# A change to a kernel

A Trainium2 kernel in raw Bass. Each change is traced through the code before it is run; then its result is given, and at the end why.

## The inputs

From the reference program:

~~~python
kernel_name = 'mk_gnn_ffn_d1_gnn_r8_753b46'
~~~

The reference program's inputs, by name, type and shape:

~~~text
x: float32 [6250, 256]
src: int32 [200000]
dst: int32 [200000]
L0_gnn_W_l: float32 [256, 256]
L0_gnn_b_l: float32 [256]
L0_gnn_W_r: float32 [256, 256]
L0_gnn_ln_gamma: float32 [256]
L0_gnn_ln_beta: float32 [256]
L0_ffn_gate_w: float32 [256, 8]
L0_ffn_gate_b: float32 [8]
L0_ffn_w1: float32 [8, 256, 1024]
L0_ffn_b1: float32 [8, 1024]
L0_ffn_w2: float32 [8, 1024, 256]
L0_ffn_b2: float32 [8, 256]
~~~

## The kernel

This version passes the check below. Parts that the changes do not touch are left out, as marked.

~~~python
from contextlib import ExitStack
import concourse.bass as bass
from concourse import mybir
F32 = mybir.dt.float32
I32 = mybir.dt.int32
F16 = mybir.dt.float16
ALU = mybir.AluOpType
ACT = mybir.ActivationFunctionType
AX = mybir.AxisListType
P = 128
N, D = 6250, 256
E = 200000
X, F = 8, 1024
CAP = -(-5 * N // (4 * X))
EPS = 1e-5
NT = -(-N // P)
LAST = N - (NT - 1) * P
DK = D // P
# ... lines 19 to 25 left out
T = 8
assert T % 2 == 0
COLS = 6
BLOCK = P * COLS
SLOTS = 4
RUNS = -(-E // (BLOCK * SLOTS))
HEAVY = 2
HEAVY_BLOCKS = 2
HEAVY_RUNS = HEAVY * HEAVY_BLOCKS * (P // 8) // SLOTS
EARLY_RUNS = HEAVY_RUNS + (T - HEAVY) * (P // 8) // SLOTS
# ... lines 36 to 41 left out
CT = -(-E // (P * P))
NC = CT * P
GD = 8
NG = T * P // GD
TG = P // GD
GW = GD * NT
ROUNDS = -(-NG // P)
GP = NG // ROUNDS
# ... lines 50 to 53 left out
CNT = D + 1
# ... lines 55 to 63 left out
class Own:
    def __init__(self, eng, sem):
        self.eng, self.sem, self.n, self.off, self.per = eng, sem, 0, None, None
    def __call__(self, ins):
        ins.then_inc(self.sem, 1)
        self.n += 1
        return ins
    def wait(self):
        self.eng.wait_ge(self.sem, self.n if self.off is None else self.off + self.n)
    def wait_apart(self, passed):
        self.wait()
        self.eng.sem_inc(passed, 1)
# ... lines 76 to 80 left out
def groups(eng, body, own=None, per=0):
    with eng.Fori(0, PAIRS) as i:
        if own:
            own.enter(i, per)
        for b in range(2):
            body(i * (2 * G) + b * G, G, b, i * 2 + b)
    if own:
        own.leave(PAIRS)
    body(NT - 1, 1, 0, 2 * PAIRS)
class Ranges:
# ... lines 91 to 95 left out
    def __getitem__(self, k):
        lo, hi = self.regs[2 * k:2 * k + 2]
        return (self.eng.snap(lo, min_val=0, max_val=self.highest - 1),
                self.eng.snap(hi, min_val=1, max_val=self.highest))
# ... lines 100 to 105 left out
def staggered(eng, ahead, body, own=None, per=0):
# ... lines 107 to 115 left out
    t0, g = (PAIRS - 1) * 2 * G, 2 * (PAIRS - 1)
# ... lines 117 to 120 left out
def gnn_moe(nc, x, src, dst, w_l, b_l, w_r, gamma, beta, gate_w, gate_b, w1, b1, w2, b2, out):
    ctx = ExitStack()
    with ctx:
# ... lines 124 to 127 left out
        def sem(name):
            return ctx.enter_context(nc.semaphore(name))
# ... lines 130 to 133 left out
        chunk_table = nc.dram_tensor("chunk_table", (2 * NC,), F32).ap()
        four_table = nc.dram_tensor("four_table", (NG * 2,), I32).ap()
        range_table = nc.dram_tensor("range_table", (2 * SLOTS * PAD_RUNS,), I32).ap()
        rows_table = nc.dram_tensor("rows_table", (P, NT, D), F32).ap()
        res_table = nc.dram_tensor("res_table", (P, NT, D), F32).ap()
        rows_flat = sb("rows", [P, NT * ROW])
        rows = rows_flat[:, :].rearrange("p (t d) -> p t d", t=NT)
# ... lines 141 to 144 left out
        resid = res[:, :].rearrange("p (t d) -> p t d", t=NT)
        pieces = res[:, :].bitcast(F16).rearrange("p (t d) -> p t d", t=NT)
        sums_flat = sb("sums", [P, (NT + 1) * CNT])
        sums_from_one = sums_flat[:, :].rearrange("p (t d) -> p t d", t=NT + 1)
# ... lines 149 to 156 stand in the diff
        edge_cols = stage_flat[:, 0:2 * NC]
        lane_col, key_col = edge_cols[:, 0:NC], edge_cols[:, NC:2 * NC]
        pad_ix = stage_flat[0:PAD_P, 0:2 * PAD_N].bitcast(I32).rearrange("p (w n) -> p w n", w=2)
        onehot = sb("onehot", [P, COLS, P], F16)
# ... lines 161 to 164 left out
        group_edges = sb("group_edges", [P, 2, ROUNDS])
        group_span = sb("group_span", [P, 2, ROUNDS])
        four_span = sb("four_span", [P, ROUNDS, 2], I32)
        chunk_span = sb("chunk_span", [P, 2, CT])
        meta = sb("meta", [1, 4], I32)
# ... lines 170 to 201 left out
        small = routing[:, NT * X:].rearrange("p (k t) -> p k t", k=6)
        four_row = routing[0:1, 0:NG * 2].bitcast(I32)
# ... lines 204 to 210 stand in the diff
        b_l_sb = sums_flat[:, o:o + D]
        beta_sb = sums_flat[:, o + D:o + 2 * D]
        n8 = NT * X
        def route(k):
            return stage_flat[:, k * n8:(k + 1) * n8].rearrange(
                "p (t e) -> p t e", e=X)
        picked, score, descend, before, place = (route(k) for k in range(5))
# ... lines 218 to 244 left out
        x_in, consts_in, b1_in, table_filled = (sem(s) for s in (
            "x_in", "consts_in", "b1_in", "table_filled"))
        pe_passed, dve_passed = sem("pe_passed"), sem("dve_passed")
        pool_consts = sem("pool_consts")
        pool_step = sem("pool_step")
        dve_step = sem("dve_step")
        high_ready, pieces_ready = sem("high_ready"), sem("pieces_ready")
        xn_ready, xn_stored, stage_free, xs_ready, transposed0, xT_sb0, r_ps0, r_sb0, r_biased, b1T_ps, b1T_sb = (
            sem(s) for s in ("xn_ready", "xn_stored", "stage_free", "xs_ready", "transposed0", "xT_sb0", "r_ps0",
                             "r_sb0", "r_biased", "b1T_ps", "b1T_sb"))
        pads_set, padded, chunks_in, spans_found, spans_stored, spans_in, fours_found, fours_stored, fours_in = (
            sem(s) for s in ("pads_set", "padded", "chunks_in", "spans_found", "spans_stored", "spans_in", "fours_found",
                             "fours_stored", "fours_in"))
        fill_ready, rows_spilled, res_spilled, res_biased, ranges_ready, tail_xs = (sem(s) for s in (
            "fill_ready", "rows_spilled", "res_spilled", "res_biased", "ranges_ready", "tail_xs"))
        cols_ps, cols_sb,  counts_ps1, counts_taken, tile_summed, sums_taken = (
# ... lines 261 to 266 stand in the diff
            "ranges_saved", "ranges_back", "over_found", "over_ps", "again_ready"))
        hots_ready = [sem(f"hots_ready{r}") for r in range(SLOTS)]
        hots_used = [sem(f"hots_used{r}") for r in range(SLOTS)]
        empty_counts, back, sums_cleared, act_passed = (sem(s) for s in (
            "empty_counts", "back", "sums_cleared", "act_passed"))
        index_in = [sem(f"index_in{s}") for s in range(SLOTS)]
        gathered = [sem(f"gathered{s}") for s in range(SLOTS)]
        slot_claimed, block_done, onehot_ready, rel_ready, sum_ps, sum_added = (sem(s) for s in (
            "slot_claimed", "block_done", "onehot_ready", "rel_ready", "sum_ps", "sum_added"))
        sums_ready, mean_ready, xT_ps2, xT_sb2, f_ps, g_sb, x1_ready, x1_stored, x2_ready, gT_ps, gT_sb, gate_ps, gate_sb = (
            sem(s) for s in ("sums_ready", "mean_ready", "xT_ps2", "xT_sb2", "f_ps", "g_sb", "x1_ready", "x1_stored",
                             "x2_ready", "gT_ps", "gT_sb", "gate_ps", "gate_sb"))
        shifted, exped, picked_ready, counts_ps, slots_ready, dispatched = (sem(s) for s in (
            "shifted", "exped", "picked_ready", "counts_ps", "slots_ready", "dispatched"))
        weights_in = [sem(f"weights_in{b}") for b in range(2)]
        rows_in = [sem(f"rows_in{b}") for b in range(2)]
        in_normed, inT_ps, inT_sb, hid_ps, hid_sb, y_ps, y_taken, y_ready = (sem(s) for s in (
            "in_normed", "inT_ps", "inT_sb", "hid_ps", "hid_sb", "y_ps", "y_taken", "y_ready"))
        b1_set = sem("b1_set")
        scattered = [sem(f"scattered{b}") for b in range(2)]
        scatter_claimed, final_free, tail_cleared = (sem(s) for s in ("scatter_claimed", "final_free", "tail_cleared"))
# ... lines 288 to 290 left out
        def _(sp):
# ... lines 292 to 296 left out
            for w, at in enumerate((src_table, dst_table)):
                sp.dma_start(at[E:PADDED].rearrange("(p n) -> p n", p=PAD_P), pad_ix[:, w, :]).then_inc(padded, 16)
            sp.wait_ge(padded, 64)
            for at, of in ((dst_chunks, dst_table), (src_chunks, src_table)):
                sp.dma_start(at.bitcast(I32).rearrange("p (t e) -> p t e", t=CT),
                             of[0:NC * P].rearrange("(t p e) -> p t e", t=CT, p=P)).then_inc(chunks_in, 16)
            for c in range(6):
                sp.dma_start(rows[:, c * G:(c + 1) * G, 0:D],
                             x[c * G * P:(c + 1) * G * P, :].rearrange("(t p) d -> p t d", p=P)).then_inc(x_in, 16)
            sp.wait_ge(tail_cleared, 1)
            sp.dma_start(rows[0:LAST, NT - 1, 0:D], x[(NT - 1) * P:N, :]).then_inc(x_in, 16)
            sp.wait_ge(spans_found, 1)
# ... lines 309 to 323 stand in the diff
                    sp.dma_start(xn_table[bass.ds(t0 * P, G * P), :].rearrange("(t p) d -> p t d", p=P),
                                 pieces[:, bass.ds(t0, G), :]).then_inc(xn_stored, 16)
# ... lines 326 to 328 left out
                sp.sem_inc(stage_free, 1)
                sp.wait_ge(r_biased, t0 + nt)
                sp.dma_start(rows_table[:, bass.ds(t0, nt), :], rows[:, bass.ds(t0, nt), 0:D]).then_inc(rows_spilled, 16)
                sp.wait_ge(res_biased, t0 + nt)
                sp.dma_start(res_table[:, bass.ds(t0, nt), :], res_stage[:, b, 0:nt, :]).then_inc(res_spilled, 16)
# ... lines 334 to 339 stand in the diff
            all_runs = sp.value_load(meta[0:1, 2:3], min_val=1, max_val=PAD_RUNS)
            with sp.Fori(0, all_runs) as k:
                for s in range(SLOTS):
                    sp.wait_ge(block_done, k * SLOTS + s + 1)
                    for at, of in ((src_ix, src_table), (dst_ix, dst_table)):
                        sp.dma_start(at[:, s, :],
                                     of[bass.ds(run_of(nc, first_run, k) * (SLOTS * BLOCK) + s * BLOCK, BLOCK)
                                        ].rearrange("(p k) -> p k", k=COLS)).then_inc(index_in[s], 16)
            sp.wait_ge(block_done, all_runs * SLOTS + SLOTS)
            sp.sem_inc(sp_passed, 1)
# ... lines 350 to 352 left out
            blocks_again = sp.value_load(again[0:1, 1:2], min_val=1, max_val=SLOTS * RUNS)
            with sp.Fori(0, blocks_again) as j:
                sp.wait_ge(block_done, all_runs * SLOTS + SLOTS + j)
# ... lines 356 to 361 stand in the diff
                    sp.dma_start(out[bass.ds(t0 * P, G * P), :].rearrange("(t p) d -> p t d", p=P),
                                 rows[:, bass.ds(t0, G), 0:D]).then_inc(x1_stored, 16)
                else:
                    sp.dma_start(out[t0 * P:N, :], rows[0:LAST, t0, 0:D]).then_inc(x1_stored, 16)
            groups(sp, store_x1)
            def load_weights(e, b):
                sp.dma_start(w1_sb[b], w1[e, :, :].rearrange("(k p) f -> p k f", p=P)).then_inc(weights_in[b], 16)
                sp.dma_start(w2_sb[b], w2[e, :, :].rearrange("(k p) d -> p k d", p=P)).then_inc(weights_in[b], 16)
                sp.dma_start(b2_sb[b], b2[e, :].rearrange("(a d) -> a d", a=1).to_broadcast([P, D])
                             ).then_inc(weights_in[b], 16)
            def load_rows(e, b):
# ... lines 373 to 377 left out
                sp.dma_start(slot_rows[b][0:TOK_LAST, TOK_TILES - 1, :],
                             slot_table[bass.ds(first + full, TOK_LAST), :]).then_inc(rows_in[b], 16)
# ... lines 380 to 394 left out
        def _(pool):
            own = Own(pool, pool_step)
            nc.gpsimd.memset(rows[:, NT - 1, :], 0.0).then_inc(tail_cleared, 1)
# ... lines 398 to 400 left out
            nc.gpsimd.affine_select(out=ident[:, :], in_=ident[:, :], compare_op=ALU.not_equal, fill=1.0, base=0,
                                    pattern=[[-1, P]], channel_multiplier=1).then_inc(pool_consts, 1)
            nc.gpsimd.affine_select(out=upper[:, :], in_=ones[:, :], compare_op=ALU.is_ge, fill=0.0, base=0,
                                    pattern=[[1, P]], channel_multiplier=-1).then_inc(pool_consts, 1)
            own(nc.gpsimd.memset(ones16[:, :], 1.0))
            own(nc.gpsimd.memset(zeros16[:, :], 0.0))
            nc.gpsimd.iota(group_base[:, :], [[-GW, NG]], base=0, channel_multiplier=0,
                           allow_small_or_imprecise_dtypes=True).then_inc(pool_consts, 1)
            nc.gpsimd.iota(lane16[:, :], [[1, GW]], base=0, channel_multiplier=0,
                           allow_small_or_imprecise_dtypes=True).then_inc(pool_consts, 1)
            for w in range(2):
                nc.gpsimd.iota(group_edges[:, w, :], [[GD * GP, ROUNDS]], base=GD * w, channel_multiplier=GD,
                               allow_small_or_imprecise_dtypes=True).then_inc(pool_consts, 1)
            nc.gpsimd.iota(count_up, [[1, NC]], base=1, channel_multiplier=0,
                           allow_small_or_imprecise_dtypes=True).then_inc(pool_consts, 1)
            nc.gpsimd.iota(lane[:, :], [[1, P]], base=0, channel_multiplier=0,
                           allow_small_or_imprecise_dtypes=True).then_inc(pool_consts, 1)
            nc.gpsimd.iota(tile_base[:, :], [[P, NT]], base=0, channel_multiplier=0,
                           allow_small_or_imprecise_dtypes=True).then_inc(pool_consts, 1)
            nc.gpsimd.iota(token_ix[:, :], [[P, NT]], base=0, channel_multiplier=1).then_inc(pool_consts, 1)
# ... lines 421 to 423 left out
            def biases(t0, nt, b, g):
                pool.wait_ge(xs_ready, g + 1)
                v = rows[:, bass.ds(t0, nt), 0:D]
                nc.gpsimd.tensor_tensor(v, v, beta_sb[:, :].unsqueeze(1).to_broadcast([P, nt, D]),
                                        ALU.add).then_inc(r_biased, nt)
                pool.wait_ge(r_sb0, t0 + nt + 2)
                v = res_stage[:, b, 0:nt, :]
                nc.gpsimd.tensor_tensor(v, v, b_l_sb[:, :].unsqueeze(1).to_broadcast([P, nt, D]),
                                        ALU.add).then_inc(res_biased, nt)
# ... lines 433 to 440 left out
            with pool.Fori(0, all_runs) as k:
                for s in range(SLOTS):
                    pool.wait_ge(index_in[s], k * 32 + 32)
                    pool.sem_inc(slot_claimed, 1)
                    for c in range(COLS):
                        nc.gpsimd.indirect_dma_start(
                            gath[:, s, c, 0:2 * D], None, xn_table,
                            bass.IndirectOffsetOnAxis(ap=src_ix[:, s, c:c + 1], axis=0)).then_inc(gathered[s], 16)
            pool.wait_ge(again_ready, 1)
            blocks_again = pool.value_load(again[0:1, 1:2], min_val=1, max_val=SLOTS * RUNS)
            with pool.Fori(0, blocks_again) as j:
                pool.wait_ge(index_in[0], all_runs * 32 + j * 32 + 32)
                pool.sem_inc(slot_claimed, 1)
                for c in range(COLS):
                    nc.gpsimd.indirect_dma_start(
                        gath[:, 0, c, 0:2 * D], None, xn_table,
                        bass.IndirectOffsetOnAxis(ap=src_ix[:, 0, c:c + 1], axis=0)).then_inc(gathered[0], 16)
# ... lines 458 to 465 left out
            with pool.Fori(0, X // 2) as i:
                for b in range(2):
                    for m in range(TOK_TILES):
# ... lines 469 to 472 left out
                        pool.sem_inc(scatter_claimed, 1)
# ... lines 474 to 477 left out
                        pool.sem_inc(final_free, 1)
        @block.tensor
        def _(pe):
# ... lines 481 to 489 left out
            pe.wait_ge(pool_consts, 10)
# ... lines 491 to 508 left out
            for q in range(COL_COPIES):
# ... lines 510 to 513 left out
                for k in range(4 * q, min(4 * q + 4, 2 * CT)):
# ... lines 515 to 517 left out
            item = pe.alloc_register("pe_item")
            chunk = [pe.alloc_register(f"pe_chunk{r}") for r in range(SLOTS)]
            for r in chunk:
# ... lines 521 to 526 stand in the diff
            more_runs = pe.value_load(meta[0:1, 1:2], min_val=1, max_val=RUNS)
            group_fours = Ranges(pe, "pe_fours", TG // 2, NC // 4)
            block_tiles = Ranges(pe, "pe_tiles", SLOTS, NT)
# ... lines 530 to 550 left out
            def sum_block(s, k, tiles):
                pe.wait_ge(gathered[s], k * (16 * COLS) + 16 * COLS)
                pe.sem_inc(pe_passed, 1)
# ... lines 554 to 564 left out
            nc.tensor.matmul(pS[:, 0:CNT], zeros16[:, :], lane16[:, 0:CNT], start=True, stop=True).then_inc(sum_ps, 1)
            def two_tiles(i, blocks, first):
                for tb in range(2):
                    for q in range(TG):
# ... lines 569 to 572 left out
                        if q == 0:
                            pe.wait_ge(counts_taken, i * (2 * TG) + tb * TG + 2)
                            pe.wait_ge(sums_taken, i * 2 + tb + 1)
# ... lines 576 to 585 left out
            pe.wait_ge(sums_taken, T + 1)
# ... lines 587 to 594 left out
            all_runs = pe.value_load(meta[0:1, 2:3], min_val=1, max_val=PAD_RUNS)
            first_block = pe.value_load(again[0:1, 0:1], min_val=0, max_val=PAD_RUNS * SLOTS - 1)
            blocks_again = pe.value_load(again[0:1, 1:2], min_val=1, max_val=SLOTS * RUNS)
            one_block = Ranges(pe, "pe_again", 1, NT)
            with pe.Fori(0, blocks_again) as j:
                one_block.load(range_row, block_of(nc, first_block, j))
# ... lines 601 to 606 stand in the diff
                        pe.wait_ge(mean_ready, t0 + j + 1)
                        transpose_rows(pT[j % 2], stage[:, b, j, 0:D], P, xT_ps2)
                    if j > 0:
# ... lines 610 to 612 left out
                        for k in range(DK):
# ... lines 614 to 618 left out
            def gate2(t0, nt, b, g):
                for j in range(nt + 1):
# ... lines 621 to 624 left out
                    if j > 0:
                        pe.wait_ge(gT_sb, t0 + j + 2)
                        if j == 1:
                            pe.wait_ge(gate_sb, g + 1)
                        for k in range(DK):
# ... lines 630 to 636 stand in the diff
            nc.tensor.matmul(pR[0][:, 0:n8], upper[:, :], flat, start=True, stop=True).then_inc(counts_ps, 1)
            nc.tensor.matmul(pR[1][:, 0:n8], ones[:, :], flat, start=True, stop=True).then_inc(counts_ps, 1)
            def rows_of(m):
# ... lines 640 to 676 left out
        def _(act):
# ... lines 678 to 683 left out
            for free, n in ((res_free, 2), (tile_summed, 1), (sums_taken, 1), (g_sb, 2), (xT_sb0, 2), (r_sb0, 2), (xT_sb2, 2), (gT_sb, 2), (gate_sb, 1), (inT_sb, 2), (hid_sb, 2)):
                act.sem_inc(free, n)
            act.wait_ge(b1T_ps, 1)
            nc.scalar.copy(b1_sb[:, :], pG[:, 0:X * FK]).then_inc(b1T_sb, 1)
            def group0(t0, nt, b, g):
                act.wait_ge(xn_ready, t0 + nt)
                act.sem_inc(act_passed, 1)
# ... lines 691 to 703 left out
            act.sem_inc(r_ps0, 2)
            groups(act, group0)
            act.wait_ge(stage_free, 2 + 2 * PAIRS + 1)
            for q in range(COL_COPIES):
                act.wait_ge(cols_ps, q + 1)
                n = min(4, 2 * CT - 4 * q) * P
                nc.scalar.copy(edge_cols[:, 4 * q * P:4 * q * P + n], pT[q % 2][:, 0:n]).then_inc(cols_sb, 1)
            act.wait_ge(rows_spilled, 16 * (2 * PAIRS + 1))
            act.wait_ge(fill_ready, 1)
# ... lines 713 to 718 stand in the diff
            act.wait_ge(fill_ready, 1)
            full = X * CAP // P
            act.dma_start(slot_table[0:full * P, :].rearrange("(p t) d -> p t d", p=P),
                          fill[:, :].unsqueeze(1).to_broadcast([P, full, ROW])).then_inc(table_filled, 16)
            act.dma_start(slot_table[full * P:X * CAP, :], fill[0:X * CAP - full * P, :]).then_inc(table_filled, 16)
            with act.Fori(0, T // 2) as i:
                for tb in range(2):
# ... lines 726 to 733 left out
                    act.sem_inc(act_passed, 1)
# ... lines 735 to 739 left out
                    act.sem_inc(act_passed, 1)
                    at = sums_from_one[:, bass.ds(i * 2 + tb, 1), :].rearrange("p a d -> p (a d)")
                    nc.scalar.activation(at[:, D:CNT], pG[:, 0:1], ACT.Copy, scale=COUNT_SCALE)
                    nc.scalar.activation(at[:, 0:D], pD[:, 0:D], ACT.Copy, scale=COUNT_SCALE).then_inc(sums_taken, 1)
            act.wait_ge(tile_summed, T + 2)
# ... lines 745 to 752 stand in the diff
            act.sem_inc(f_ps, 2)
            act.sem_inc(gate_ps, 2)
            act.wait_ge(sums_ready, 1)
            def linear2(t0, nt, b, g):
                def mean(j):
                    nc.scalar.activation(stage[:, b, j, 0:D],
                                         sums[:, bass.ds(t0 + j, 1), 0:D].rearrange("p a d -> p (a d)"), ACT.Copy,
                                         scale=rdeg[:, bass.ds(t0 + j, 1)]).then_inc(mean_ready, 1)
                mean(0)
                for j in range(nt + 2):
# ... lines 763 to 768 left out
                    if j > 1:
                        act.wait_ge(f_ps, t0 + j + 1)
                        act.sem_inc(act_passed, 1)
                        nc.scalar.activation(resid[:, bass.ds(t0 + j - 2, 1), :].rearrange("p a d -> p (a d)"),
                                             pR[j % 2][:, 0:D], ACT.Gelu).then_inc(g_sb, 1)
            def gate2(t0, nt, b, g):
                for j in range(nt):
                    act.wait_ge(gT_ps, t0 + j + 1)
                    act.wait_ge(gate_ps, t0 + j + 1)
                    nc.scalar.copy(x2T[:, j % 2, :], pH[j % 2][:, 0:D]).then_inc(gT_sb, 1)
# ... lines 779 to 785 stand in the diff
            act.wait_ge(b1T_sb, 1)
            act.wait_ge(counts_ps, 2)
            act.sem_inc(hid_ps, 2)
            def input_tiles(tok0):
                for m in range(TOK_TILES):
                    n = P if m < TOK_TILES - 1 else TOK_LAST
                    act.wait_ge(inT_ps, tok0 + m + 1 + TOK_TILES)
                    nc.scalar.copy(inT[:, :, m * P:m * P + n],
                                   pT[m % 2][:, 0:D].rearrange("p (k c) -> p k c", k=DK)[:, :, 0:n]
                                   ).then_inc(inT_sb, 1)
            def two_experts(i, last):
                for b in range(2):
                    tok0 = i * (2 * TOK_TILES) + b * TOK_TILES
                    nc.scalar.copy(b1_now[:, b, :], b1_sb[:, bass.ds(i * (2 * FK) + b * FK, FK)]).then_inc(b1_set, 1)
# ... lines 800 to 815 left out
        def _(dve):
            own = Own(dve, dve_step)
            for free, n in ((stage_free, 2), (inT_ps, TOK_TILES), (block_done, SLOTS), (sum_added, 1), *((used, 4) for used in hots_used), (counts_taken, 2), (y_taken, 2), (y_ps, 1),
                            (final_free, 2)):
                dve.sem_inc(free, n)
# ... lines 821 to 838 left out
            def moments(views):
                dve.sem_inc(dve_passed, 1)
# ... lines 841 to 858 left out
            nc.vector.engine_nop().then_inc(spans_found, 1)
# ... lines 860 to 864 left out
            own(nc.vector.tensor_scalar(taken.bitcast(I32), src_chunks.bitcast(I32), 7, None, ALU.logical_shift_right))
            own.wait()
            own(nc.vector.tensor_copy(src_chunks, taken.bitcast(I32)))
# ... lines 868 to 953 stand in the diff
                rsqrt(nt)
                dve.wait_ge(stage_free, g + 1)
                for j in range(nt):
                    nc.vector.tensor_scalar(stage[:, b, j, 0:D], tile_rows(t0 + j), rs[:, j:j + 1], nmr[:, j:j + 1],
                                            ALU.mult, ALU.add).then_inc(xn_ready, 1)
                dve.wait_ge(xn_ready, t0 + nt)
                v = rows[:, bass.ds(t0, nt), 0:D]
                nc.vector.tensor_tensor(v, v, stage[:, b, 0:nt, 0:D], ALU.add).then_inc(xs_ready, 1)
                dve.wait_ge(high_ready, g + 1)
                dve.sem_inc(dve_passed, 1)
                nc.vector.scalar_tensor_tensor(pieces[:, bass.ds(t0, nt), D:2 * D], stage[:, b, 0:nt, 0:D], SCALE,
# ... lines 965 to 970 stand in the diff
            chunk = [dve.alloc_register(f"dve_chunk{r}") for r in range(SLOTS)]
            for r in chunk:
# ... lines 973 to 975 left out
            dve.reg_mov(summed, T)
            dve.wait_ge(fours_in, 16)
            dve.wait_ge(fill_ready, 1 + SLOTS)
            first_run = dve.value_load(meta[0:1, 0:1], min_val=0, max_val=RUNS - 1)
# ... lines 980 to 982 left out
            def one_hots(g, q):
                r = q % SLOTS
                with dve.Fori(*group_fours[q % (TG // 2)]) as n:
                    for h in range(4):
                        dve.reg_add(chunk[r], chunk[r], 1)
                        dve.wait_ge(hots_used[r], dve.snap(chunk[r]))
                        dve.sem_inc(dve_passed, 1)
# ... lines 990 to 994 left out
            def sum_block(s, k, tiles):
                dve.wait_ge(index_in[s], k * 32 + 32)
                dve.sem_inc(dve_passed, 1)
                with dve.Fori(*tiles) as t:
# ... lines 999 to 1003 left out
                    nc.vector.tensor_tensor(v, v, pS[:, 0:CNT], ALU.add).then_inc(sum_added, 1)
# ... lines 1005 to 1032 left out
            dve.wait_ge(sums_taken, T + 2)
            dve.wait_ge(lanes_kept, T)
# ... lines 1035 to 1053 left out
            nc.vector.engine_nop().then_inc(again_ready, 1)
            v = sums_flat[:, CNT:(T + 1) * CNT]
            dve.wait_ge(sum_added, dve.snap(item) + 1)
            dve.sem_inc(dve_passed, 1)
# ... lines 1058 to 1060 left out
            all_runs = dve.value_load(meta[0:1, 2:3], min_val=1, max_val=PAD_RUNS)
            first_block = dve.value_load(again[0:1, 0:1], min_val=0, max_val=PAD_RUNS * SLOTS - 1)
            blocks_again = dve.value_load(again[0:1, 1:2], min_val=1, max_val=SLOTS * RUNS)
# ... lines 1064 to 1066 left out
                sum_block(0, all_runs + j, one_block[0])
            dve.wait_ge(sum_added, dve.snap(item) + 1)
            dve.wait_ge(sum_ps, dve.snap(item) + 1)
# ... lines 1070 to 1076 stand in the diff
            own(nc.vector.reciprocal(rdeg[:, :], rdeg[:, :]))
            own.wait()
# ... lines 1079 to 1084 stand in the diff
                for j in range(nt):
                    own(nc.vector.scalar_tensor_tensor(stage[:, b, j, 0:D], tile_res(t0 + j), mv[:, j, 0:1],
                                                       gamma_sb, ALU.subtract, ALU.mult))
                own.wait()
                for j in range(nt):
                    own(nc.vector.scalar_tensor_tensor(tile_rows(t0 + j), stage[:, b, j, 0:D], rs[:, j:j + 1],
                                                       tile_rows(t0 + j), ALU.mult, ALU.add))
# ... lines 1092 to 1096 left out
                for j in range(nt):
                    nc.vector.tensor_scalar(stage[:, b, j, 0:D], tile_rows(t0 + j), rs[:, j:j + 1], nmr[:, j:j + 1],
                                            ALU.mult, ALU.add).then_inc(x2_ready, 1)
                nc.vector.engine_nop().then_inc(x1_ready, 1)
# ... lines 1101 to 1158 left out
            nc.vector.engine_nop().then_inc(slots_ready, 1)
            HUGE = 3.4028234e38
            def norm_rows(tok0, b, turn):
                dve.wait_ge(rows_in[b], turn)
                for m in range(TOK_TILES):
# ... lines 1164 to 1166 left out
                    nc.vector.tensor_scalar(normed[m][0:n, :], r[0:n, m, 0:D], r[0:n, m, RSTD:RSTD + 1],
                                            r[0:n, m, NMR:NMR + 1], ALU.mult, ALU.add).then_inc(in_normed, 1)
# ... lines 1169 to 1217 left out
~~~

## The check

Each version is built for the chip and then run in the instruction-level simulator with its race detector on. The run must end, and the outputs must be finite and agree with the reference within bounds. A version can fail by a data race, a semaphore race, a deadlock, NaN or inf, wrong values, a read of memory that it has not written, or a refusal by the build. The simulator fills memory that was never written with NaN and refuses most reads of bytes that still belong to an earlier tile.

## Change 1, to the kernel above

~~~diff
--- before.py
+++ after.py
@@ -149,8 +149,6 @@
         sums = sums_from_one[:, 1:NT + 1, :]
         gath_flat = sb("gath", [P, SLOTS * COLS * GROW // 2])
         gath = gath_flat[:, :].bitcast(F16).rearrange("p (s k d) -> p s k d", s=SLOTS, k=COLS)
-        chunk_ranges = gath_flat[:, 0:2 * NC].rearrange("p (q w t) -> p w t q", w=2, q=P)
-        reached = gath_flat[:, 2 * NC:3 * NC]
         res_stage = gath_flat[:, 0:2 * G * D].rearrange("p (b g d) -> p b g d", b=2, g=G)
         stage_flat = sb("stage", [P, 2 * G * ROW])
         stage = stage_flat[:, :].rearrange("p (b g d) -> p b g d", b=2, g=G)
@@ -204,7 +202,12 @@
         fill = sb("fill", [P, ROW])
         dst_chunks, src_chunks, dst_f, lane_f, key_f, count_up = (
             sums_flat[:, k * NC:(k + 1) * NC] for k in range(6))
+        SPARE = 6 * NC + DK * D + 2 * D
+        assert SPARE + 8 * RUNS <= (NT + 1) * CNT
         lane_key_f = sums_flat[:, 3 * NC:5 * NC]
+        block_f = sums_flat[0:1, SPARE:SPARE + 8 * RUNS]
+        ranges_flat, reached = sums_flat[:, 0:2 * NC], dst_f
+        chunk_ranges = ranges_flat.rearrange("p (q w t) -> p w t q", w=2, q=P)
         o = 6 * NC
         w_r_sb = sums_flat[:, o:o + DK * D].rearrange("p (k d) -> p k d", k=DK)
         o += DK * D
@@ -261,6 +264,7 @@
             sem(s) for s in ("cols_ps", "cols_sb",  "counts_ps1",
                              "counts_taken", "tile_summed", "sums_taken"))
         lanes_kept = sem("lanes_kept")
+        group_back, keys_made = sem("group_back"), sem("keys_made")
         sp_passed, ranges_found = sem("sp_passed"), sem("ranges_found")
         res_free, all_added, w_l_in = sem("res_free"), sem("all_added"), sem("w_l_in")
         ranges_saved, ranges_back, over_found, over_ps, again_ready = (sem(s) for s in (
@@ -309,15 +313,9 @@
             sp.dma_start(chunk_table.rearrange("(p w t) -> p w t", w=2, p=P), chunk_span[:, :, :]
                          ).then_inc(spans_stored, 16)
             sp.wait_ge(spans_stored, 16)
-            sp.dma_start(gath_flat[:, 0:2 * NC], chunk_table.rearrange("(a c) -> a c", a=1).to_broadcast([P, 2 * NC])
+            sp.wait_ge(keys_made, 1)
+            sp.dma_start(ranges_flat, chunk_table.rearrange("(a c) -> a c", a=1).to_broadcast([P, 2 * NC])
                          ).then_inc(spans_in, 16)
-            sp.wait_ge(fours_found, 1)
-            sp.dma_start(four_table.rearrange("(r p c) -> p r c", r=ROUNDS, p=GP), four_span[0:GP, :, :]
-                         ).then_inc(fours_stored, 16)
-            sp.wait_ge(fours_stored, 16)
-            sp.dma_start(four_row[:, :], four_table.rearrange("(a c) -> a c", a=1)).then_inc(fours_in, 16)
-            sp.wait_ge(ranges_found, 1)
-            sp.dma_start(range_table.rearrange("(a c) -> a c", a=1), range_row).then_inc(ranges_saved, 16)
             def store_xn(t0, nt, b, g):
                 sp.wait_ge(pieces_ready, t0 + nt)
                 if nt == G:
@@ -334,6 +332,13 @@
                 sp.wait_ge(res_spilled, g * 16 + 16)
                 sp.sem_inc(res_free, 1)
             groups(sp, store_xn)
+            sp.wait_ge(fours_found, 1)
+            sp.dma_start(four_table.rearrange("(r p c) -> p r c", r=ROUNDS, p=GP), four_span[0:GP, :, :]
+                         ).then_inc(fours_stored, 16)
+            sp.wait_ge(fours_stored, 16)
+            sp.dma_start(four_row[:, :], four_table.rearrange("(a c) -> a c", a=1)).then_inc(fours_in, 16)
+            sp.wait_ge(ranges_found, 1)
+            sp.dma_start(range_table.rearrange("(a c) -> a c", a=1), range_row).then_inc(ranges_saved, 16)
             sp.wait_ge(ranges_saved, 16)
             sp.wait_ge(ranges_ready, 1)
             first_run = sp.value_load(meta[0:1, 0:1], min_val=0, max_val=RUNS - 1)
@@ -356,6 +361,14 @@
                 for at, of in ((src_ix, src_table), (dst_ix, dst_table)):
                     sp.dma_start(at[:, 0, :], of[bass.ds(block_of(nc, first_block, j) * BLOCK, BLOCK)
                                                  ].rearrange("(p k) -> p k", k=COLS)).then_inc(index_in[0], 16)
+            sp.wait_ge(sums_taken, T + 2)
+            def load_back(t0, nt, b, g):
+                at = bass.ds(t0, nt) if nt > 1 else slice(t0, t0 + 1)
+                sp.dma_start(resid[:, at, :], res_table[:, at, :]).then_inc(back, 16)
+                sp.dma_start(rows[:, at, 0:D], rows_table[:, at, :]).then_inc(back, 16)
+                sp.wait_ge(back, g * 32 + 32)
+                sp.sem_inc(group_back, 1)
+            groups(sp, load_back)
             def store_x1(t0, nt, b, g):
                 sp.wait_ge(x1_ready, g + 1)
                 if nt == G:
@@ -521,6 +534,7 @@
                 pe.reg_mov(r, 0)
             pe.reg_mov(item, 0)
             pe.wait_ge(fours_in, 16)
+            pe.wait_ge(ranges_ready, 1)
             pe.wait_ge(r_sb0, NT + 2)
             pe.wait_ge(empty_counts, 1)
             first_run = pe.value_load(meta[0:1, 0:1], min_val=0, max_val=RUNS - 1)
@@ -601,6 +615,7 @@
                 sum_block(0, all_runs + j, one_block[0])
             pe.wait_ge(w_l_in, 32)
             def linear2(t0, nt, b, g):
+                pe.wait_ge(group_back, g + 1)
                 for j in range(nt + 1):
                     if j < nt:
                         pe.wait_ge(xT_sb2, t0 + j + 1)
@@ -630,7 +645,6 @@
                             last = nc.tensor.matmul(pG[:, (j - 1) * X:j * X], x2T[:, (j - 1) % 2, k * P:(k + 1) * P],
                                                     gate_w_sb[:, k, :], start=(k == 0), stop=(k == DK - 1))
                         last.then_inc(gate_ps, 1)
-            pe.wait_ge(back, 32)
             staggered(pe, linear2, gate2)
             pe.wait_ge(picked_ready, 1)
             flat = picked.rearrange("p t e -> p (t e)")
@@ -713,6 +727,7 @@
             nc.scalar.copy(rows_flat[:, NT * P // 2:NT * P], fill[:, 0:1].to_broadcast([P, NT * P // 2])
                            ).then_inc(empty_counts, 1)
             act.wait_ge(res_biased, NT)
+            act.wait_ge(ranges_ready, 1)
             nc.scalar.copy(sums_flat[:, T * CNT:], fill[:, 0:1].to_broadcast([P, (NT + 1 - T) * CNT]))
             nc.scalar.copy(sums_flat[:, 0:T * CNT], fill[:, 0:1].to_broadcast([P, T * CNT])
                            ).then_inc(sums_cleared, 1)
@@ -745,8 +760,6 @@
             nc.scalar.activation(sums_from_one[:, T, D:CNT], pG[:, 0:1], ACT.Copy, scale=COUNT_SCALE)
             nc.scalar.activation(sums_from_one[:, T, 0:D], pD[:, 0:D], ACT.Copy,
                                  scale=COUNT_SCALE).then_inc(sums_taken, 1)
-            act.dma_start(rows[:, :, 0:D], rows_table).then_inc(back, 16)
-            act.dma_start(resid, res_table).then_inc(back, 16)
             act.wait_ge(all_added, 1)
             act.dma_start(w_l_sb, w_l.rearrange("(k p) n -> p k n", p=P)).then_inc(w_l_in, 16)
             act.dma_start(gamma_sb, gamma.rearrange("(a d) -> a d", a=1).to_broadcast([P, D])).then_inc(w_l_in, 16)
@@ -779,7 +792,6 @@
                 act.wait_ge(gate_ps, t0 + nt + 2)
                 nc.scalar.copy(logits[:, bass.ds(t0, nt), :],
                                pG[:, 0:nt * X].rearrange("p (t e) -> p t e", e=X)).then_inc(gate_sb, 1)
-            act.wait_ge(back, 32)
             staggered(act, linear2, gate2)
             act.wait_ge(shifted, 1)
             nc.scalar.activation(before[:, :, :], before[:, :, :], ACT.Exp).then_inc(exped, 1)
@@ -868,86 +880,7 @@
             own.wait()
             own(nc.vector.scalar_tensor_tensor(key_f, dst_f, float(NT), src_chunks, ALU.mult, ALU.add))
             own.wait()
-            dve.wait_ge(pool_consts, 10)
-            dve.wait_ge(spans_in, 16)
-            def in_cols(v):
-                return v.rearrange("p (t q) -> p t q", t=CT)
-            def reach(r, w, op, at):
-                own(nc.vector.scalar_tensor_tensor(in_cols(reached[0:GP, :]), chunk_ranges[0:GP, 1 - w, :, :],
-                                                   group_edges[0:GP, w, r:r + 1], in_cols(count_up[0:GP, :]),
-                                                   op, ALU.mult))
-                own.wait()
-                own(nc.vector.tensor_reduce(at, reached[0:GP, :], AX.X, ALU.max))
-                own.wait()
-            for r in range(ROUNDS):
-                reach(r, 1, ALU.is_lt, group_span[0:GP, 1, r:r + 1])
-            own(nc.vector.tensor_scalar(count_up, count_up, -1.0, float(NC + 1), ALU.mult, ALU.add))
-            own.wait()
-            for r in range(ROUNDS):
-                reach(r, 0, ALU.is_ge, group_span[0:GP, 0, r:r + 1])
-            lo, hi = group_span[0:GP, 0, :], group_span[0:GP, 1, :]
-            own(nc.vector.tensor_scalar(lo, lo, -1.0, float(NC), ALU.mult, ALU.add))
-            own(nc.vector.tensor_scalar(hi, hi, 3.0, None, ALU.add))
-            own.wait()
-            own(nc.vector.tensor_scalar(lo, lo, float(NC - 4), None, ALU.min))
-            own.wait()
-            lo_i, hi_i = four_span[0:GP, :, 0], four_span[0:GP, :, 1]
-            own(nc.vector.tensor_copy(lo_i, lo))
-            own(nc.vector.tensor_copy(hi_i, hi))
-            own.wait()
-            own(nc.vector.tensor_scalar(four_span[0:GP, :, :], four_span[0:GP, :, :], 2, None, ALU.logical_shift_right))
-            own.wait()
-            own(nc.vector.tensor_copy(lo, lo_i))
-            own(nc.vector.tensor_copy(hi, hi_i))
-            own.wait()
-            own(nc.vector.scalar_tensor_tensor(hi, lo, 1.0, hi, ALU.add, ALU.max))
-            own.wait()
-            nc.vector.tensor_copy(hi_i, hi).then_inc(fours_found, 1)
-            blocks = SLOTS * RUNS
-            spans = range_row[:, :].rearrange("p (b c) -> p b c", c=2)
-            own(nc.vector.memset(spans[:, :, 0], NT - 1))
-            own(nc.vector.memset(spans[:, :, 1], NT))
-            own.wait()
-            top, back_up, seen, found = (stage_flat[0:1, k * RUNS:(k + 1) * RUNS] for k in range(4))
-            at_block = stage_flat[0:1, 4 * RUNS:4 * RUNS + blocks]
-            for w, op in enumerate((ALU.min, ALU.max)):
-                own(nc.vector.tensor_copy(in_cols(reached[0:1, :]), chunk_ranges[0:1, w, :, :]))
-                own.wait()
-                own(nc.vector.tensor_reduce(at_block, reached[0:1, 0:blocks * COLS].rearrange(
-                    "p (b c) -> p b c", c=COLS), AX.X, op))
-                own.wait()
-                own(nc.vector.tensor_copy(spans[:, 0:blocks, w], at_block))
-                own.wait()
-            own(nc.vector.tensor_scalar(spans[:, 0:blocks, :], spans[:, 0:blocks, :], 7, None, ALU.logical_shift_right))
-            own.wait()
-            own(nc.vector.tensor_scalar(spans[:, 0:blocks, 1], spans[:, 0:blocks, 1], 1.0, None, ALU.add))
-            own.wait()
-            nc.vector.engine_nop().then_inc(ranges_found, 1)
-            dve.wait_ge(ranges_saved, 16)
-            for w in range(2):
-                own(nc.vector.tensor_scalar(spans[:, 0:blocks, w], spans[:, 0:blocks, w], float(T + w),
-                                            float(NT - 1 + w), ALU.max, ALU.min))
-            own(nc.vector.tensor_reduce(top, reached[0:1, 0:blocks * COLS].rearrange(
-                "p (r c) -> p r c", r=RUNS), AX.X, ALU.max))
-            own(nc.vector.tensor_scalar(back_up, count_up[0:1, 0:RUNS], -float(NC - RUNS), None, ALU.add))
-            own.wait()
-            own(nc.vector.scalar_tensor_tensor(seen, top, float(T * P), back_up, ALU.is_ge, ALU.mult))
-            own.wait()
-            own(nc.vector.tensor_reduce(found[:, 0:1], seen, AX.X, ALU.max))
-            own.wait()
-            own(nc.vector.tensor_scalar(found[:, 1:2], found[:, 0:1], -1.0, float(RUNS), ALU.mult, ALU.add))
-            own.wait()
-            own(nc.vector.tensor_scalar(found[:, 0:1], found[:, 1:2], float(RUNS - 1), None, ALU.min))
-            own.wait()
-            own(nc.vector.tensor_scalar(found[:, 1:2], found[:, 0:1], -1.0, float(RUNS - EARLY_RUNS), ALU.mult, ALU.add))
-            own.wait()
-            own(nc.vector.tensor_scalar(found[:, 1:2], found[:, 1:2], 1.0, None, ALU.max))
-            own.wait()
-            own(nc.vector.tensor_scalar(found[:, 2:3], found[:, 1:2], float(EARLY_RUNS), None, ALU.add))
-            own.wait()
-            own(nc.vector.tensor_copy(meta[:, 0:3], found[:, 0:3]))
-            own.wait()
-            nc.vector.engine_nop().then_inc(ranges_ready, 1)
+            nc.vector.engine_nop().then_inc(keys_made, 1)
             dve.wait_ge(x_in, 16 * 7)
             def group0(t0, nt, b, g):
                 moments([tile_rows(t0 + j) for j in range(nt)])
@@ -965,6 +898,86 @@
                                                pieces[:, bass.ds(t0, nt), 0:D], ALU.mult, ALU.subtract
                                                ).then_inc(pieces_ready, nt)
             groups(dve, group0, own, 2 * (2 * G + RSQRT_STEPS))
+            dve.wait_ge(pool_consts, 10)
+            dve.wait_ge(spans_in, 16)
+            def in_cols(v):
+                return v.rearrange("p (t q) -> p t q", t=CT)
+            def reach(r, w, op, at):
+                own(nc.vector.scalar_tensor_tensor(in_cols(reached[0:GP, :]), chunk_ranges[0:GP, 1 - w, :, :],
+                                                   group_edges[0:GP, w, r:r + 1], in_cols(count_up[0:GP, :]),
+                                                   op, ALU.mult))
+                own.wait()
+                own(nc.vector.tensor_reduce(at, reached[0:GP, :], AX.X, ALU.max))
+                own.wait()
+            for r in range(ROUNDS):
+                reach(r, 1, ALU.is_lt, group_span[0:GP, 1, r:r + 1])
+            own(nc.vector.tensor_scalar(count_up, count_up, -1.0, float(NC + 1), ALU.mult, ALU.add))
+            own.wait()
+            for r in range(ROUNDS):
+                reach(r, 0, ALU.is_ge, group_span[0:GP, 0, r:r + 1])
+            lo, hi = group_span[0:GP, 0, :], group_span[0:GP, 1, :]
+            own(nc.vector.tensor_scalar(lo, lo, -1.0, float(NC), ALU.mult, ALU.add))
+            own(nc.vector.tensor_scalar(hi, hi, 3.0, None, ALU.add))
+            own.wait()
+            own(nc.vector.tensor_scalar(lo, lo, float(NC - 4), None, ALU.min))
+            own.wait()
+            lo_i, hi_i = four_span[0:GP, :, 0], four_span[0:GP, :, 1]
+            own(nc.vector.tensor_copy(lo_i, lo))
+            own(nc.vector.tensor_copy(hi_i, hi))
+            own.wait()
+            own(nc.vector.tensor_scalar(four_span[0:GP, :, :], four_span[0:GP, :, :], 2, None, ALU.logical_shift_right))
+            own.wait()
+            own(nc.vector.tensor_copy(lo, lo_i))
+            own(nc.vector.tensor_copy(hi, hi_i))
+            own.wait()
+            own(nc.vector.scalar_tensor_tensor(hi, lo, 1.0, hi, ALU.add, ALU.max))
+            own.wait()
+            nc.vector.tensor_copy(hi_i, hi).then_inc(fours_found, 1)
+            blocks = SLOTS * RUNS
+            spans = range_row[:, :].rearrange("p (b c) -> p b c", c=2)
+            own(nc.vector.memset(spans[:, :, 0], NT - 1))
+            own(nc.vector.memset(spans[:, :, 1], NT))
+            own.wait()
+            top, back_up, seen, found = (block_f[:, k * RUNS:(k + 1) * RUNS] for k in range(4))
+            at_block = block_f[:, 4 * RUNS:4 * RUNS + blocks]
+            for w, op in enumerate((ALU.min, ALU.max)):
+                own(nc.vector.tensor_copy(in_cols(reached[0:1, :]), chunk_ranges[0:1, w, :, :]))
+                own.wait()
+                own(nc.vector.tensor_reduce(at_block, reached[0:1, 0:blocks * COLS].rearrange(
+                    "p (b c) -> p b c", c=COLS), AX.X, op))
+                own.wait()
+                own(nc.vector.tensor_copy(spans[:, 0:blocks, w], at_block))
+                own.wait()
+            own(nc.vector.tensor_scalar(spans[:, 0:blocks, :], spans[:, 0:blocks, :], 7, None, ALU.logical_shift_right))
+            own.wait()
+            own(nc.vector.tensor_scalar(spans[:, 0:blocks, 1], spans[:, 0:blocks, 1], 1.0, None, ALU.add))
+            own.wait()
+            nc.vector.engine_nop().then_inc(ranges_found, 1)
+            dve.wait_ge(ranges_saved, 16)
+            for w in range(2):
+                own(nc.vector.tensor_scalar(spans[:, 0:blocks, w], spans[:, 0:blocks, w], float(T + w),
+                                            float(NT - 1 + w), ALU.max, ALU.min))
+            own(nc.vector.tensor_reduce(top, reached[0:1, 0:blocks * COLS].rearrange(
+                "p (r c) -> p r c", r=RUNS), AX.X, ALU.max))
+            own(nc.vector.tensor_scalar(back_up, count_up[0:1, 0:RUNS], -float(NC - RUNS), None, ALU.add))
+            own.wait()
+            own(nc.vector.scalar_tensor_tensor(seen, top, float(T * P), back_up, ALU.is_ge, ALU.mult))
+            own.wait()
+            own(nc.vector.tensor_reduce(found[:, 0:1], seen, AX.X, ALU.max))
+            own.wait()
+            own(nc.vector.tensor_scalar(found[:, 1:2], found[:, 0:1], -1.0, float(RUNS), ALU.mult, ALU.add))
+            own.wait()
+            own(nc.vector.tensor_scalar(found[:, 0:1], found[:, 1:2], float(RUNS - 1), None, ALU.min))
+            own.wait()
+            own(nc.vector.tensor_scalar(found[:, 1:2], found[:, 0:1], -1.0, float(RUNS - EARLY_RUNS), ALU.mult, ALU.add))
+            own.wait()
+            own(nc.vector.tensor_scalar(found[:, 1:2], found[:, 1:2], 1.0, None, ALU.max))
+            own.wait()
+            own(nc.vector.tensor_scalar(found[:, 2:3], found[:, 1:2], float(EARLY_RUNS), None, ALU.add))
+            own.wait()
+            own(nc.vector.tensor_copy(meta[:, 0:3], found[:, 0:3]))
+            own.wait()
+            nc.vector.engine_nop().then_inc(ranges_ready, 1)
             dve.wait_ge(cols_sb, COL_COPIES)
             dve.wait_ge(rows_spilled, 16 * (2 * PAIRS + 1))
             item = dve.alloc_register("dve_item")
@@ -1070,7 +1083,6 @@
             v = sums[:, bass.ds(dve.snap(summed, min_val=0, max_val=NT - 1), 1), :].rearrange("p a d -> p (a d)")
             nc.vector.tensor_tensor(v, v, pS[:, 0:CNT], ALU.add).then_inc(all_added, 1)
             dve.wait_ge(all_added, 1)
-            dve.wait_ge(back, 32)
             dve.wait_ge(w_l_in, 32)
             own(nc.vector.tensor_scalar(rdeg[:, :], sums[:, :, D], 1.0, None, ALU.max))
             own.wait()
@@ -1079,6 +1091,7 @@
             nc.vector.tensor_scalar(rdeg[:, :], rdeg[:, :], 1.0 / SCALE, None, ALU.mult).then_inc(sums_ready, 1)
             dve.wait_ge(sums_ready, 1)
             def group2(t0, nt, b, g):
+                dve.wait_ge(group_back, g + 1)
                 dve.wait_ge(g_sb, t0 + nt + 2)
                 moments([tile_res(t0 + j) for j in range(nt)])
                 rsqrt(nt)
~~~

### Trace

**Step 1. The diff, hunk by hunk.**
- Views: `chunk_ranges` and `reached` leave `gath_flat`. They become `ranges_flat` (`sums_flat[:, 0:2 * NC]`) and `dst_f` (2NC to 3NC). `block_f` is new, at `SPARE` on partition 0.
- Semaphores: `group_back` and `keys_made` are new.
- SP: the spans load waits for `keys_made`. The fours and ranges traffic moves behind `groups(sp, store_xn)`. `load_back` is new, ahead of `store_x1`.
- PE: a `ranges_ready` wait is added. `back` becomes a per-group `group_back` wait in `linear2`.
- ACT: a `ranges_ready` wait goes before the clears of `sums_flat`. Both reload DMAs and the `back` wait go.
- DVE: `keys_made` is raised after `key_f`. The span search moves behind group0, its scratch moves from `stage_flat` to `block_f`, and `back` becomes `group_back`.

**Step 2. Sizes.** NT = 49, CT = 13, NC = 1664, RUNS = ceil(200000/3072) = 66. The six x loads and the tail give 6·G = 48, so G = 8 and PAIRS = 3. `SPARE` = 9984 + 512 + 512 = 11008. `block_f` ends at 11008 + 528 = 11536, and `sums_flat` has 50·257 = 12850 columns, so the assert holds. Inside `block_f`, four pieces of 66 plus `at_block` of 4·66 = 264 make 528 exactly. `w_r_sb` takes 9984 to 10496, and `b_l_sb` and `beta_sb` run to 11008, so neither is touched. Dtypes match the old scratch (F32, one partition). Any other view of `sums_flat` in left-out lines cannot be checked.

**Step 3. Does the spans DMA overwrite chunks still being read?** It writes columns 0 to 3328, which are `dst_chunks` and `src_chunks`. The last printed reader is `own(nc.vector.scalar_tensor_tensor(key_f, dst_f, float(NT), src_chunks, ...))`. `own.wait()` follows, and it covers every earlier counted `own` instruction; only then comes `engine_nop().then_inc(keys_made, 1)`. SP waits for `keys_made` before the DMA. The old loads into those bytes finished before DVE used them, through `chunks_in`. The order is closed.

**Step 4. Does `reached` clobber something live?** It is `dst_f`, last read by `key_f` and completed by the same wait. `lane_key_f` spans 3NC to 5NC and `count_up` 5NC to 6NC, so PE's transposes of lanes and keys read other bytes. DVE flips `count_up` only after `pool_consts` reaches 10. `chunk_ranges` is read after `spans_in` reaches 16, and the DMA fills all 128 partitions and 3328 columns, so no unwritten byte is read.

**Step 5. Can the reordered SP and DVE streams block each other?** DVE raises `spans_found`, then `keys_made`, then waits `x_in` 112. SP has issued all seven x loads before its `spans_found` wait. SP then enters `store_xn`, which needs `pieces_ready`, `r_biased` and `res_biased` from group0. DVE's group0 needs none of the fours or ranges results. After group0, DVE raises `fours_found`, then `ranges_found`, and waits `ranges_saved`. SP, out of its groups, waits `fours_found`, stores, loads `four_row`, waits `ranges_found` and stores. The two sequences agree. PE's `fours_in` and `ranges_ready` waits follow its column transposes, and ACT copies those columns before its own `ranges_ready` wait. No cycle appears.

**Step 6. The clear of `sums_flat` by ACT.** Without the old order, zeros could land in `ranges_flat`, `reached` or `block_f` during the search. ACT now holds at `act.wait_ge(ranges_ready, 1)`, after `res_biased` NT. DVE raises `ranges_ready` after the `own.wait()` behind the `meta` copy, the last use of `found`. `back_up`, the last reader of `count_up`, is earlier still. The `cols_ps` waits release `lane_key_f`; `r_biased` reaches ACT through `rows_spilled`, and `res_biased` covers `b_l_sb` and the matmuls on `w_r_sb`. All users of the buffer are done before the clear.

**Step 7. Scratch in `stage_flat`.** After group0 that buffer receives `edge_cols` from ACT, so the old position of `top` and `found` would have collided with the later search. The move to `block_f` removes that collision; no moved line still names `stage_flat`.

**Step 8. Readers of `meta` and `range_row`.** Formerly group0 came after `ranges_ready` on DVE, so anything downstream of `xn_ready` was ordered for free. Now each reader needs its own wait. SP has `sp.wait_ge(ranges_ready, 1)` before `value_load`. PE has the new wait ahead of `first_run`. DVE wrote both itself and waited. Pool also uses `all_runs`, but the lines ahead of its loop (433 to 440) are left out; whether they wait for `ranges_ready` is unseen, and no finding can rest on it.

**Step 9. The clamp of `spans` against the table store.** SP saves `range_row` before the clamp; DVE waits `ranges_saved` 16 before rewriting. The full increment means the DMA has finished reading. This part moved intact.

**Step 10. `load_back` on SP.** `sums_taken` starts with 1, gains T in ACT's loop and 1 at the last activation, so T + 2 is that last one. ACT formerly issued the reloads just after issuing that activation; SP now waits for its completion, which is later. ACT itself had waited `rows_spilled`, and SP waited each `res_spilled`, so both tables are complete. The wait stands after SP's again-loop, and nothing in that loop's printed producers waits for `group_back`.
Trip g = 0 copies tiles 0 to 7, and `back` goes 0 to 32. Trip g = 3 copies tiles 24 to 31 and waits 128. Trip g = 6 copies tile 48 through `slice(48, 49)` and waits 224. Both DMAs of a trip must land before the next is issued, so increments from different groups cannot fill one another's count. `group_back` reaches g + 1.

**Step 11. ACT lost its `back` wait; can Gelu write `resid` under a reload?** ACT writes tile t0 + j − 2 after `f_ps` reaches t0 + j + 1. With 2 credits, j = 2 and t0 = 0 needs 3, which is PE's first finished tile. PE starts `linear2` with `pe.wait_ge(group_back, g + 1)`. So Gelu on group g follows its reload through PE. For tile 8 the threshold is 11, meaning nine PE tiles, the ninth behind `group_back` 2. `mean` touches only `stage`, `sums` and `rdeg`. The chain holds.

**Step 12. DVE and the x1 store.** `group2` waits `group_back` g + 1 before `tile_res` and `tile_rows`, and `g_sb` covers the Gelu output. SP stores rows only after `x1_ready`, by which time all reloads are done. The removed DVE `back` wait guarded nothing between itself and `group2`: `rdeg` comes from `sums`. The argument g that `staggered` hands to `linear2` is in left-out lines; the printed tail `g = 2 * (PAIRS - 1)` with `t0 = (PAIRS - 1) * 2 * G` fits the same numbering.

**Step 13. `gath_flat`.** `res_stage` no longer shares bytes with the range tables, so ACT's group0 writes there lose a hazard and gain none.

**Step 14. Weighing.** No fault shows in the printed lines. The riskiest new access is the use of `sums_flat` for the search after group0, closed by `act.wait_ge(ranges_ready, 1)` before the clears. Next is Gelu into `resid`, closed by PE's `group_back` wait through `f_ps`. What remains is Pool's unseen wait before reading `meta`; if absent, it would be a data race. The forecast is a pass.

Verdict before the run: it passes the check (chance of passing: 77 in 100).

### Result

The version passed the check.

## Why change 1 passed

A near version read memory that it had not written, or went out of bounds:

~~~text
RuntimeError: Attempt to read data for sbuf tensor meta (id: 20) accessed memory that's uninitialized
~~~

From that version to this one:

~~~diff
--- before.py
+++ after.py
@@ -535,4 +535,5 @@
             pe.reg_mov(item, 0)
             pe.wait_ge(fours_in, 16)
+            pe.wait_ge(ranges_ready, 1)
             pe.wait_ge(r_sb0, NT + 2)
             pe.wait_ge(empty_counts, 1)
@@ -727,4 +728,5 @@
                            ).then_inc(empty_counts, 1)
             act.wait_ge(res_biased, NT)
+            act.wait_ge(ranges_ready, 1)
             nc.scalar.copy(sums_flat[:, T * CNT:], fill[:, 0:1].to_broadcast([P, (NT + 1 - T) * CNT]))
             nc.scalar.copy(sums_flat[:, 0:T * CNT], fill[:, 0:1].to_broadcast([P, T * CNT])
~~~

The place most likely to break is the handover of the range results. Before the change, DVE raised `ranges_ready` and only then ran `group0`. PE's `pe.wait_ge(r_sb0, NT + 2)` and ACT's `act.wait_ge(res_biased, NT)`, both downstream of `group0`, therefore also implied that `meta` was written and the search finished. With the search moved behind `groups(dve, group0, ...)`, they imply neither. `fours_in` does not help, because `fours_found` is raised before `tensor_copy(meta[:, 0:3], found[:, 0:3])`.

The near version lacks both `ranges_ready` waits. Its message names an uninitialized read of `meta` but no instruction. The likely reader is PE's `first_run = pe.value_load(meta[0:1, 0:1], ...)`, which `pe.wait_ge(ranges_ready, 1)` now holds until DVE's copy has completed.

ACT's wait does a different job: it keeps the two `nc.scalar.copy` clears of `sums_flat` off `ranges_flat`, `reached`, `count_up` and `block_f` while DVE still searches there. That wait removed alone was not run.

The deciding rule comes from the code and the message: a consumer on another engine needs a wait that follows the producer's write. The skill's overview says the same, that engines synchronize only through semaphores.

On a chip. No chip run of this version is shown, and a pass in the simulator leaves that open.

The trace in hindsight. The forecast was right. Step 8 decided it: it saw that the order through `xn_ready` was lost and named PE's new wait ahead of `first_run`. Step 6 closed ACT's clears in the same way. Step 14 ranked the `sums_flat` clear as the riskiest access, while the near run failed on `meta`, which step 8 had covered. Step 8 left Pool's wait open and step 12 the g that `staggered` passes; both rest on left-out lines, and step 11 relies on that g too. The pass shows that neither doubt fails the check, but the lines themselves stay unseen.

To carry over. When a producer's block is moved later on its engine, list every other engine that reads its results or reuses its scratch, and check that each one's wait still follows the block rather than work that used to come after it.
